# A change to a kernel

A Trainium2 kernel in Tile. Each change is traced through the code before it is run; then its result is given, and at the end why.

## The inputs

From the reference program:

~~~python
kernel_name = 'mk_seq_preln_d4_jaxref_r8_cfc5b4'
~~~

The reference program's inputs, by name, type and shape:

~~~text
L0_attn_x: float32 [1, 2048, 128]
L0_attn_Wqkv: float32 [384, 128]
L0_attn_bqkv: float32 [384]
L0_attn_Wo: float32 [128, 128]
L0_attn_bo: float32 [128]
L0_ffn_w1: float32 [128, 512]
L0_ffn_b1: float32 [512]
L0_ffn_w2: float32 [512, 128]
L0_ffn_b2: float32 [128]
L1_attn_Wq: float32 [128, 16, 64]
L1_attn_bq: float32 [16, 64]
L1_attn_Wk: float32 [128, 16, 64]
L1_attn_bk: float32 [16, 64]
L1_attn_Wv: float32 [128, 16, 64]
L1_attn_bv: float32 [16, 64]
L1_attn_Wo: float32 [16, 64, 128]
L1_attn_bo: float32 [128]
L1_ffn_w_gate: int32 [384, 128]
L1_ffn_w_up: int32 [384, 128]
L1_ffn_w_down: int32 [128, 384]
L2_attn_Wp: float32 [128, 128]
L2_attn_bp: float32 [128]
L2_attn_Wq: float32 [128, 128]
L2_attn_bq: float32 [128]
L2_attn_Wk: float32 [128, 128]
L2_attn_bk: float32 [128]
L2_attn_Wv: float32 [128, 128]
L2_attn_bv: float32 [128]
L2_attn_Wo: float32 [128, 128]
L2_attn_bo: float32 [128]
L2_ffn_router_w: float32 [128, 8]
L2_ffn_router_b: float32 [8]
L2_ffn_expert_w: float32 [8, 128, 128]
L2_ffn_expert_b: float32 [8, 128]
L3_attn_Wk: float32 [32, 128]
L3_attn_Wv: float32 [32, 128]
L3_attn_Wq: float32 [32, 128]
L3_attn_Wo: float32 [128, 32]
L3_attn_ckw: float32 [32, 4]
L3_attn_ckb: float32 [32]
L3_attn_cvw: float32 [32, 4]
L3_attn_cvb: float32 [32]
L3_attn_cqw: float32 [32, 4]
L3_attn_cqb: float32 [32]
L3_attn_mW1: float32 [32, 32]
L3_attn_mW2: float32 [32, 32]
L3_attn_aW: float32 [32, 128]
L3_attn_ab: float32 [32]
L3_attn_eW: float32 [32, 128]
L3_attn_eb: float32 [32]
L3_attn_tW: float32 [32, 128]
L3_attn_tb: float32 [32]
L3_attn_norm_g: float32 [128]
L3_attn_gW: float32 [128, 128]
L3_attn_gb: float32 [128]
L3_ffn_gate_w: float32 [8, 128]
L3_ffn_gate_b: float32 [8]
L3_ffn_w1: float32 [8, 128, 176]
L3_ffn_b1: float32 [8, 176]
L3_ffn_w3: float32 [8, 128, 176]
L3_ffn_b3: float32 [8, 176]
L3_ffn_w2: float32 [8, 176, 128]
L3_ffn_b2: float32 [8, 128]
L3_ffn_sw1: float32 [128, 176]
L3_ffn_sb1: float32 [176]
L3_ffn_sw3: float32 [128, 176]
L3_ffn_sb3: float32 [176]
L3_ffn_sw2: float32 [176, 128]
L3_ffn_sb2: float32 [128]
~~~

## The kernel

This version passes the check below. Parts that the changes do not touch are left out, as marked.

~~~python
from contextlib import ExitStack
import numpy as np
import concourse.bass as bass
import concourse.tile as tile
from concourse import mybir
from concourse._compat import with_exitstack
from concourse.masks import make_identity
F32 = mybir.dt.float32
F32R = mybir.dt.float32r
I32 = mybir.dt.int32
BF = mybir.dt.bfloat16
AF = mybir.ActivationFunctionType
ALU = mybir.AluOpType
AX = mybir.AxisListType
PSUM = bass.MemoryType.PSUM
DRAM = bass.MemoryType.DRAM
N = 2048
D = 128
NG = 4
ISQ8 = 8.0 ** -0.5
def f32(ap):
    return ap.bitcast(F32)
def f32r(ap):
    return ap.bitcast(F32R)
HOLD, FREE = 1, 2
class Stream:
    def __init__(self, gens, rate, queue):
        self.gens, self.rate, self.queue = gens, rate, queue
        self.credit, self.bank, self.free = 0.0, None, False
class Kern:
    def __init__(self, ctx, tc, I, out):
        self.tc, self.nc, self.I, self.out = tc, tc.nc, I, out
        self.ctx = ctx
        self.uid = 0
        self.streams = []
        self.cur = None
        self.held = [None, None]
        self.bank = 0
    def nm(self, s):
        self.uid += 1
        return f"{s}_{self.uid}"
    def add(self, gen, rate=1.0, queue=None):
        for s in self.streams:
            if queue is not None and s.queue == queue:
                s.gens.append(gen)
                return
        self.streams.append(Stream([gen], rate, queue))
    def advance(self, s):
        if s.bank is None and not s.free and all(h is not None for h in self.held):
            return False
        self.cur = s
        try:
            y = next(s.gens[0])
        except StopIteration:
            y = None
            s.gens.pop(0)
            if not s.gens:
                self.streams.remove(s)
        self.cur = None
        s.free = y == FREE
        if y != HOLD and s.bank is not None:
            self.held[s.bank] = None
            s.bank = None
        return True
    def step(self):
        for s in list(self.streams):
            s.credit = min(s.credit + s.rate, 3.0)
            while s.credit >= 1.0 and s.gens and self.advance(s):
                s.credit -= 1.0
    def turn(self):
        for s in list(self.streams):
            self.advance(s)
    def drain(self, only=None):
        while any(only is None or g in only for s in self.streams for g in s.gens):
            self.turn()
    def drain_queue(self, queue):
        while any(s.queue == queue for s in self.streams):
            self.turn()
    def rate(self, queue, rate):
        for s in self.streams:
            if s.queue == queue:
                s.rate = rate
    def pm(self, name):
        s = self.cur
        n = len(self.held)
        free = [(self.bank + 1 + i) % n for i in range(n) if self.held[(self.bank + 1 + i) % n] is None]
        if s is None:
            b = free[0]
        else:
            b = free[0] if free else s.bank
            if s.bank is not None:
                self.held[s.bank] = None
            s.bank = b
            self.held[b] = s
        self.bank = b
        if b < 2:
            return self.ps_m.tile([128, 512], F32, tag=f"m{b}", name=self.nm(name), bufs=1)
        return self.late[b - 2]
    def more_banks(self, name):
        t = [self.ps_s.tile([128, 1024], F32, tag="s", name=f"{name}{i}") for i in range(2)]
        self.late = [t[i][:, 512 * k:512 * k + 512] for i in range(2) for k in range(2)]
        self.held += [None] * 4
    def fewer_banks(self):
        self.held = self.held[:2]
        self.bank = 0
    def split(self, hi, lo, src, act=False):
        nc = self.nc
        if act:
            nc.scalar.copy(hi, src)
        else:
            nc.vector.tensor_copy(hi, src)
        nc.vector.tensor_tensor(lo, src, f32(hi), ALU.subtract)
    def load_split(self, pool, stage, src, n, name, tag="wraw"):
        nc = self.nc
        hi = pool.tile([128, n], F32R, name=name + "_hi")
        lo = pool.tile([128, n], F32R, name=name + "_lo")
        for o in range(0, n, 512):
            m = min(512, n - o)
            raw = stage.tile([128, 512], F32, tag=tag, name=self.nm(name + "_raw"))
            nc.sync.dma_start(raw[:, :m], src[:, o:o + m])
            self.split(hi[:, o:o + m], lo[:, o:o + m], raw[:, :m], act=True)
        return hi, lo
    def mm3(self, out, w, x, start=True, stop=True):
        nc = self.nc
        (wh, wl), (xh, xl) = w, x
        nc.tensor.matmul(out, wh, xh, start=start, stop=False)
        nc.tensor.matmul(out, wh, xl, start=False, stop=False)
        nc.tensor.matmul(out, wl, xh, start=False, stop=stop)
    def g_ln(self, xt, n, pool, hi, lo, xf=None, xbufs=1, act=True, q=""):
        nc = self.nc
        m = 2 if q else 4
        st = pool.tile([128, m, 6], F32, tag="ln_st" + q, name=self.nm("ln_st"))
        mv = pool.tile([128, m, 2], F32, tag="ln_mv" + q, name=self.nm("ln_mv"))
        rs = pool.tile([128, m], F32, tag="ln_rs" + q, name=self.nm("ln_rs"))
        xh = pool.tile([128, m, 128], F32, tag="ln_xh" + q, name=self.nm("ln_xh"), bufs=xbufs)
        for i in range(n):
            nc.vector.bn_stats(st[:, i, :], xt[:, i, :])
        for i in range(n):
            nc.vector.bn_aggr(mv[:, i, :], st[:, i, :])
        nc.vector.tensor_scalar(rs[:, :n], mv[:, :n, 1], 1e-5, None, ALU.add)
        yield
# ... lines 142 to 151 left out
        yield HOLD
        if xf is not None:
            nc.scalar.copy(xf[:, :w], pt[:, :w])
            nc.vector.tensor_copy(hi, pt[:, :w])
            nc.vector.tensor_tensor(lo, xf[:, :w], f32(hi), ALU.subtract)
        else:
            self.split(hi, lo, pt[:, :w], act=act)
        yield
    def setup(self):
        nc, tc, ctx = self.nc, self.tc, self.ctx
        self.cst = ctx.enter_context(tc.tile_pool(name="cst", bufs=1))
        d = self.dram = ctx.enter_context(tc.tile_pool(name="dram", bufs=1, space=DRAM))
        self.ps_s = ctx.enter_context(tc.tile_pool(name="ps_s", bufs=2, space=PSUM))
        self.ps_o = ctx.enter_context(tc.tile_pool(name="ps_o", bufs=1, space=PSUM))
        self.ps_t = ctx.enter_context(tc.tile_pool(name="ps_t", bufs=1, space=PSUM))
        self.ps_m = ctx.enter_context(tc.tile_pool(name="ps_m", bufs=1, space=PSUM))
        self.ident = self.cst.tile([128, 128], F32, name="ident")
        make_identity(nc, self.ident)
        self.cneg = self.cst.tile([128, 4], F32, name="cneg")
        nc.vector.memset(self.cneg, -0.5)
        self.cpos = self.cst.tile([128, 16], F32, name="cpos")
        nc.vector.memset(self.cpos, 0.5)
        self.x2d = d.tile([N, D], F32, name="x2d")
        self.KX = [d.tile([8, 128, 2, 512], F32, name=f"KX{g}") for g in range(NG)]
        self.Vd = [d.tile([512, 1024], F32, name=f"Vd{g}") for g in range(NG)]
        self.QHd = [d.tile([1024, 512], F32, name=f"QHd{g}") for g in range(NG)]
        self.QLd = [d.tile([1024, 512], F32, name=f"QLd{g}") for g in range(NG)]
        self.x3g = d.tile([N, D], F32, name="x3g")
        self.WQK = d.tile([8, 128, 4, 128], F32, name="WQK")
        self.WV = d.tile([2, 128, 2, 512], F32, name="WV")
    def layer0(self):
        nc, tc, I = self.nc, self.tc, self.I
        with ExitStack() as c:
            pw = c.enter_context(tc.tile_pool(name="l0w", bufs=1))
            p1 = c.enter_context(tc.tile_pool(name="l0p1", bufs=1))
            p2 = c.enter_context(tc.tile_pool(name="l0p2", bufs=2))
            xd = I["x"].rearrange("(h p) d -> p h d", p=128)
            x0 = {}
            def load_x(g):
                x0[g] = self.q1.tile([128, 4, 128], F32, name=f"x0_{g}")
                nc.sync.dma_start(x0[g], xd[:, 4 * g:4 * g + 4, :])
            load_x(ORDER[0])
            wqkv = self.load_split(pw, p2, I["p0w"][:, 0:384], 384, "wqkv")
            P0 = pw.tile([128, 396], F32, name="P0")
# ... lines 196 to 199 left out
            xTd = [self.dram.tile([128, 2, 512], F32, name=f"xTd{g}") for g in range(NG)]
            qkvd = self.dram.tile([N, 384], F32, name="qkvd")
            m0 = self.dram.tile([16, 2048], F32, name="m0")
            vtok = p1.tile([128, 16, 128], F32, name="vtok")
            half = p1.tile([1, 16], F32, name="half")
            fi = p1.tile([1, 1], I32, name="fi")
            zero = p1.tile([128, 4, 16], F32, name="zero")
            nc.gpsimd.memset(zero, 0.0)
            xT0 = {}
            def front_norm(g):
                xT0[g] = xT = p2.tile([128, 2, 512], F32R, tag="xT", name=f"xT{g}", bufs=4)
                yield from self.g_ln(x0[g], 4, p2, xT[:, 0], xT[:, 1], xbufs=2)
                nc.sync.dma_start(xTd[g], f32(xT))
            nrm, dg = {}, {}
            def front_head(g, i):
                xT = xT0[g]
                h = 4 * g + i
                if i == 0:
                    nrm[g] = p2.tile([128, 4, 32], F32, tag="nrm", name=f"nrm{g}")
                    dg[g] = p2.tile([128, 4, 16], F32, tag="dg", name=f"dg{g}")
# ... lines 220 to 223 left out
                qt = p2.tile([128, 384], F32, tag="qt", name=f"qt{h}")
# ... lines 225 to 228 left out
                sq = p2.tile([128, 16, 16], F32, tag="sq", name=f"sq{h}")
                nc.scalar.activation(sq, v4[:, :, 0:16], AF.Square)
                qk = p2.tile([128, 16, 8], F32, tag="qk", name=f"qk{h}")
# ... lines 232 to 236 left out
            def front_shift(g):
                bnd = p2.tile([128, 4, 3], F32, tag="bnd", name=f"bnd{g}")
                ball = p2.tile([128, 4, 3], F32, tag="ball", name=f"ball{g}")
# ... lines 240 to 245 left out
                ub = p2.tile([128, 3, 4], F32, tag="ub", name=f"ub{g}")
# ... lines 247 to 252 left out
                mf = p2.tile([128, 4, 16], F32R, tag="mf", name=f"mf{g}")
# ... lines 254 to 256 left out
                if g == ORDER[3]:
                    fl = p1.tile([1, 2], F32, name="fl")
# ... lines 259 to 261 left out
            def front(g):
                for i in range(4):
                    yield from front_head(g, i)
                yield from front_shift(g)
            vaug = []
            for i in range(2):
                va = p1.tile([128, 2, 16, 32], F32, name=f"vaug{i}")
# ... lines 269 to 271 left out
            def stack_part(p, S, xs, u):
                pp = self.pm(f"pp{p}_{u}")
                for k in range(2):
                    jc = slice((2 * u + k) * 128, (2 * u + k) * 128 + 128)
                    self.mm3(pp[:, 256 * k:256 * k + 256], (wqk[0][:, jc], wqk[1][:, jc]), (f32r(xs[:, 0]), f32r(xs[:, 1])))
                yield HOLD
                y = p2.tile([128, 512], F32, tag="sy", name=f"sy{p}_{u}", bufs=1)
                hp = p2.tile([128, 512], F32R, tag="sh", name=f"sh{p}_{u}", bufs=1)
                nc.vector.tensor_tensor(y.rearrange("p (k t) -> p k t", k=2), pp.rearrange("p (k t) -> p k t", k=2), bqk[:, 2 * u:2 * u + 2].unsqueeze(2).to_broadcast([128, 2, 256]), ALU.add)
                nc.vector.tensor_scalar(hp, y, sgn, None, ALU.mult)
                nc.vector.scalar_tensor_tensor(S[:, 2 * u:2 * u + 2].rearrange("p k h t -> p (k h t)"), y, ml, f32(hp), ALU.mult, ALU.add)
                yield
            qkz = {}
            def stacks(p):
                g, q = p // 2, p % 2
                xs = p2.tile([128, 2, 256], F32, tag="xs", name=f"xs{p}", bufs=1)
                nc.sync.dma_start(xs, xTd[g][:, :, 256 * q:256 * q + 256])
                S = p1.tile([128, 8, 2, 128], F32R, tag="S", name=f"S{p}")
                yield
                for u in range(4):
                    yield from stack_part(p, S, xs, u)
                yield from spread(p, S)
            def spread(p, S):
                qz = p2.tile([128, 16, 128], F32, tag="qz", name=f"qz{p}")
                kz = p2.tile([128, 16, 128], F32, tag="kz", name=f"kz{p}")
# ... lines 297 to 316 left out
            def post(p, hf, ob):
                g = p // 2
                if hf == 0:
                    at[p] = p2.tile([128, 2, 16, 8], F32, tag="at", name=f"at{p}")
# ... lines 321 to 324 left out
                rc = p2.tile([128, 4, 4], F32, tag="rc", name=f"rc{p}_{hf}")
# ... lines 326 to 331 left out
                if hf == 0:
                    return
                pt = self.pm(f"att{p}")
                aT = p2.tile([128, 256], F32, tag="aT", name=f"aT{p}", bufs=1)
# ... lines 336 to 343 left out
                yield HOLD
                if g not in x1:
                    x1[g] = x0[g]
                    nc.gpsimd.tensor_tensor(x1[g], x1[g], bo.unsqueeze(1).to_broadcast([128, 4, 128]), ALU.add)
# ... lines 348 to 351 left out
            def ffn(g):
                xt = x1[g]
                xh = self.q1.tile([128, 2, 512], F32R, tag="f_x", name=f"f_x{g}")
                yield from self.g_ln(xt, 4, self.q2, xh[:, 0], xh[:, 1], act=False)
                hT = self.q1.tile([128, 4, 512], F32, tag="f_h", name=f"f_h{g}")
                for ch in range(4):
# ... lines 358 to 375 left out
                if g < 3:
                    nc.sync.dma_start(self.x2d[r:r + 512, :].rearrange("(i p) d -> p i d", p=128), xt)
                else:
                    nc.sync.dma_start(self.x2d[r:r + 384, :].rearrange("(i p) d -> p i d", p=128), xt[:, 0:3])
                    nc.sync.dma_start(self.x2d[r + 384:N, :], xt[0:127, 3, :])
# ... lines 381 to 388 left out
            def flush():
                while pend:
                    pend.pop(0)()
            def attention(p, obs=None):
                qz, kz = qkz[p]
                va = vaug[p % 2]
                step = self.step if obs is None else (lambda: None)
                new = []
                O = {}
                def av(hf, t, E):
                    if t == 0:
                        O[hf] = (self.ps_o, self.ps_t)[hf].tile([128, 512], F32, tag="ot"[hf], name=f"O{p}_{hf}")
# ... lines 401 to 404 left out
                    if t == 15:
                        ob = obs[hf] if obs else p2.tile([128, 512], F32, tag="ob", name=f"ob{p}_{hf}")
# ... lines 407 to 410 left out
                for hf in range(2):
                    for t in range(16):
                        E = []
                        for a in range(2):
                            ps = self.ps_s.tile([128, 1024], F32, tag="s", name=f"s{p}_{hf}_{t}_{a}")
# ... lines 416 to 418 left out
                            e = p2.tile([128, 1024], F32, tag="E", name=f"E{p}_{hf}_{t}_{a}", bufs=5)
# ... lines 420 to 424 left out
                        pend.append(lambda hf=hf, t=t, E=E: av(hf, t, E))
                return new
            pairs = [2 * g + q for g in ORDER for q in range(2)]
            g0 = ORDER[0]
# ... lines 429 to 434 left out
            S = p1.tile([128, 8, 2, 128], F32R, tag="S", name="S_start")
            for gens in ([front_head(g0, 0), front_head(g0, 1)] + [stack_part(pairs[0], S, f32(xT0[g0])[:, :, 0:256], u) for u in range(4)], [front_head(g0, 2), front_head(g0, 3)]):
                for g in gens:
                    self.add(g)
                self.drain()
# ... lines 440 to 452 left out
            P1 = self.q1.tile([128, 900], F32, name="P1")
# ... lines 454 to 486 left out
    def rowmax0(self, qkvd, m0, p1, p2):
        nc, tc = self.nc, self.tc
        with tc.tile_pool(name="rm", bufs=1) as pool, tc.For_i(0, 16, 1) as h:
            t = p2.tile([128, 1, 384], F32, tag="qt", name="rm_t")
            nc.sync.dma_start(t, qkvd.rearrange("(h p) c -> p h c", p=128)[:, bass.ds(h, 1), :])
            qkT = p1.tile([8, 2, 2048], F32, tag="S", name="rm_qkT")
# ... lines 493 to 498 left out
            mx = pool.tile([128, 16, 4], F32, name="rm_mx")
# ... lines 500 to 504 left out
            mm = pool.tile([128, 16], F32, name="rm_mm")
# ... lines 506 to 508 left out
            mr = pool.tile([16, 128], F32R, name="rm_mr")
            nc.vector.tensor_copy(mr, pt[:16, :128])
            nc.sync.dma_start(m0[bass.ds(h, 1), :].rearrange("a (j t) -> (a j) t", j=16), f32(mr))
    def prep_pools(self, c):
        tc, nc = self.tc, self.nc
        self.q1 = c.enter_context(tc.tile_pool(name="l1q1", bufs=1, side="right"))
        self.q2 = c.enter_context(tc.tile_pool(name="l1q2", bufs=2, side="right"))
        P2 = self.q1.tile([128, 1168], F32, name="P2")
# ... lines 517 to 519 left out
        self.bq8 = self.q1.tile([128, 8], F32, name="bq8")
        nc.vector.tensor_scalar(self.bq8, bq, 0.125, None, ALU.mult)
        self.one2 = self.q1.tile([128, 2], F32R, name="one2")
        nc.vector.tensor_copy(self.one2, P2[:, 1040:1042])
        self.nkq = self.q1.tile([128, 2, NG, 8], F32, name="nkq")
        self.ready = [-1] * NG
        self.carry1 = self.q1.tile([128, 2, 1], F32R, name="carry1")
        self.x3T = self.q1.tile([128, 2, 513], F32R, name="x3T")
    def weights1(self):
        nc, I = self.nc, self.I
        for half in range(2):
            for k, (o, s) in enumerate(((1024, 1.0), (0, 0.125))):
                raw = self.q1.tile([128, 512], F32, tag="vs", name=self.nm("w1raw"))
                w = self.q1.tile([128, 2, 512], F32R, tag="wvt", name=self.nm("w1s"))
# ... lines 534 to 542 left out
        for half in range(2):
            raw = self.q1.tile([128, 512], F32, tag="vs", name=self.nm("w1raw"))
            w = self.q1.tile([128, 2, 512], F32R, tag="wvt", name=self.nm("w1s"))
# ... lines 546 to 551 left out
    def proj(self, kq, g, p, w, x, bias):
# ... lines 553 to 556 left out
        h = self.q2.tile([128, 512], F32R, tag="kh", name=f"kh{kq}{g}_{p}")
        l = self.q2.tile([128, 512], F32R, tag="kl", name=f"kl{kq}{g}_{p}")
        sq = self.q2.tile([128, 512], F32R, tag="ksq", name=f"ksq{kq}{g}_{p}", bufs=1)
# ... lines 560 to 563 left out
        if kq == 0:
            for a in range(2):
                rr, ro = slice(64 * a, 64 * a + 64), slice(64 - 64 * a, 128 - 64 * a)
                nc.sync.dma_start(self.KX[g][p, rr, a, :], f32(h)[rr])
                nc.sync.dma_start(self.KX[g][p, ro, a, :], f32(l)[rr])
        else:
            rows = slice(128 * p, 128 * p + 128)
            nc.sync.dma_start(self.QHd[g][rows], f32(h))
# ... lines 572 to 578 left out
    def pair_weights(self, p):
        w = self.q2.tile([128, 4, 128], F32, tag="wqk", name=self.nm("wqkt"))
        self.nc.sync.dma_start(w, self.WQK[p])
        return w
    def l1_prep(self, g, xt):
        nc = self.nc
        xT = self.x3T if g == 3 else self.q1.tile([128, 2, 513], F32R, tag="pxT", name=f"pxT{g}")
        if g == 2:
            self.x2T = xT
        w = self.pair_weights(0)
        yield from self.g_ln(xt, 4, self.q2, xT[:, 0, 1:513], xT[:, 1, 1:513], act=False)
        if g != 3:
            nc.vector.tensor_copy(xT[:, :, 0:1], f32(self.carry1))
        if g == 2:
            nc.vector.tensor_copy(self.x3T[:, :, 0:1], f32(xT)[:, :, 512:513])
        else:
            nc.vector.tensor_copy(self.carry1, f32(xT)[:, :, 512:513])
        xk = (xT[:, 0, 1:513], xT[:, 1, 1:513])
        xq = (xT[:, 0, 0:512], xT[:, 1, 0:512])
        for hf in range(2):
            hc = slice(512 * hf, 512 * hf + 512)
            wv = self.q1.tile([128, 2, 512], F32, tag="wvt", name=f"wvt{g}_{hf}")
            nc.sync.dma_start(wv, self.WV[hf])
            yield
            for i in range(4):
# ... lines 604 to 607 left out
                vs = self.q2.tile([128, 512], F32, tag="kh", name=f"vs{g}_{i}_{hf}")
# ... lines 609 to 619 left out
    def queries(self, g, xT):
        xq = (xT[:, 0, 0:512], xT[:, 1, 0:512])
        w = self.pair_weights(0)
        for p in range(8):
            wn = w
            if p < 7:
                w = self.pair_weights(p + 1)
            yield from self.proj(1, g, p, wn, xq, self.bq8)
    def bound1(self, n):
        nc = self.nc
        p1 = self.q1
        ub = p1.tile([2, 2, 8], F32, tag="ub1", name=f"ub1{n}")
        um = p1.tile([128, 1], F32, tag="um1", name=f"um1{n}")
        u = p1.tile([128, 4], F32, tag="u1", name=f"u1{n}")
        for k in range(2):
            nc.vector.tensor_reduce(ub[:, k], self.nkq[0:2, k, 1 if k and n < NG else 0:n].rearrange("p g h -> p h g"), AX.X, ALU.max)
        nc.vector.tensor_tensor(ub[:, 0], ub[:, 0], ub[:, 1], ALU.mult)
        nc.vector.memset(um, 0.0)
# ... lines 638 to 644 left out
        if n < NG:
            self.nshift = self.cst.tile([128, 1], F32, name="nshift")
            nc.vector.tensor_scalar(self.nshift, u[:, 2:3], -0.5, None, ALU.mult)
            return
        self.gmask = self.cst.tile([128, 1], I32, name="gmask")
        nc.vector.tensor_scalar(u[:, 3:4], u[:, 2:3], 46.0, None, ALU.is_le)
        nc.vector.tensor_scalar(self.gmask, u[:, 3:4], -1.0, 1.0, ALU.mult, ALU.add)
        zt = self.q2.tile([128, 512], F32, tag="kh", name="zt")
# ... lines 653 to 655 left out
    def general_attention(self):
        nc, tc, I = self.nc, self.tc, self.I
        att = self.dram.tile([N, 1024], F32, name="g_att")
        with tc.tile_pool(name="gp1", bufs=1) as p1:
            P3 = p1.tile([128, 1152], F32, name="g_P3")
            nc.sync.dma_start(P3, I["p3"])
            for hd in range(16):
# ... lines 663 to 665 left out
                for nme in "qk":
                    t = p1.tile([64, 2048], F32, tag="g_" + nme, name=f"g_{nme}{hd}")
                    for g in range(NG):
                        c = slice(512 * g, 512 * g + 512)
                        u = p1.tile([64, 512], F32, tag="g_l", name=f"g_{nme}l{hd}_{g}")
                        nc.sync.dma_start(t[:, c], self.QHd[g][64 * hd:64 * hd + 64, :] if nme == "q" else self.KX[g][p, rr, a, :])
                        nc.sync.dma_start(u, self.QLd[g][64 * hd:64 * hd + 64, :] if nme == "q" else self.KX[g][p, ro, a, :])
                        nc.vector.tensor_tensor(t[:, c], t[:, c], u, ALU.add)
                    qk.append(t)
                v = p1.tile([128, 16, 64], F32, tag="g_v", name=f"g_v{hd}")
                for g in range(NG):
                    nc.sync.dma_start(v[:, 4 * g:4 * g + 4], self.Vd[g][:, 64 * hd:64 * hd + 64].rearrange("(c p) f -> p c f", p=128))
                with tc.For_i(0, 16, 1) as sc:
                    q = p1.tile([64, 128], F32, tag="g_qs", name=f"g_qs{hd}")
                    nc.vector.tensor_copy(q, qk[0].rearrange("p (c s) -> p c s", s=128)[:, bass.ds(sc, 1), :].rearrange("p c s -> p (c s)"))
                    E = p1.tile([128, 2048], F32, tag="g_E", name=f"g_E{hd}")
                    m = p1.tile([128, 8], F32, tag="g_m", name=f"g_m{hd}")
                    pss = [self.ps_s.tile([128, 1024], F32, tag="s", name=f"g_s{hd}_{i}") for i in range(2)]
# ... lines 684 to 694 left out
                    ET = p1.tile([128, 2048], F32, tag="g_ET", name=f"g_ET{hd}")
# ... lines 696 to 701 left out
                    po = self.ps_o.tile([128, 512], F32, tag="o", name=f"g_o{hd}")
                    for t in range(16):
                        nc.tensor.matmul(po[:, :64], ET[:, 128 * t:128 * t + 128], v[:, t, :], start=(t == 0), stop=(t == 15))
                    o = p1.tile([128, 64], F32, tag="g_on", name=f"g_on{hd}")
                    nc.vector.tensor_scalar(o, po[:, :64], m[:, 5:6], None, ALU.mult)
                    nc.sync.dma_start(att.rearrange("(c p) f -> p c f", p=128)[:, bass.ds(sc, 1), 64 * hd:64 * hd + 64], o.unsqueeze(1))
            with tc.For_i(0, 16, 1) as sc:
                a = p1.tile([128, 1, 1024], F32, name="g_a")
                x = p1.tile([128, 1, 128], F32, name="g_x")
                nc.sync.dma_start(a, att.rearrange("(c p) f -> p c f", p=128)[:, bass.ds(sc, 1), :])
                nc.sync.dma_start(x, self.x2d.rearrange("(c p) f -> p c f", p=128)[:, bass.ds(sc, 1), :])
                po = self.ps_o.tile([128, 512], F32, tag="o", name="g_po")
                for p in range(8):
                    pt = self.pm(f"g_at{p}")
                    nc.tensor.transpose(pt[:, :128], a[:, 0, 128 * p:128 * p + 128], self.ident)
                    aT = p1.tile([128, 128], F32, tag="g_aT", name=f"g_aT{p}")
# ... lines 718 to 722 left out
    def l1_block(self, b, seq, early=False):
# ... lines 724 to 728 left out
        x3 = p2.tile([128, 4, 128], F32, tag="x3", name=f"x3{b}")
        nc.sync.dma_start(x3[:, :nt], self.x2d[r0:r0 + w, :].rearrange("(i p) d -> p i d", p=128))
        nc.gpsimd.tensor_tensor(x3[:, :nt], x3[:, :nt], self.bo1.unsqueeze(1).to_broadcast([128, nt, 128]), ALU.add)
        S = {}
        def fin(p):
# ... lines 734 to 740 left out
            rc = p2.tile([128, 512], F32, tag="rc", name=f"rc1{b}_{p}", bufs=1)
# ... lines 742 to 751 left out
        def av(p, ts, E):
# ... lines 753 to 759 left out
            m = n // tt
            pool = () if early and p < 2 else (3, 7, 11) if tt == 1 else (3, 5)
            if m == 0:
                s["E"] = E
            elif m == 1:
                nc.vector.tensor_tensor(s["es"], s["E"], E, ALU.add)
            elif m + 1 == pool[0] if pool else False:
                s["E"] = E
            elif m in pool:
                if m == pool[0]:
                    s["esp"] = p2.tile([128, 1024], F32, tag="esp", name=f"esp{b}_{p}", bufs=1)
                nc.gpsimd.tensor_tensor(s["esp"], s["E"] if m == pool[0] else s["esp"], E, ALU.add)
            else:
                nc.vector.tensor_tensor(s["es"], s["es"], E, ALU.add)
            if n + tt == 16:
                s["ob"] = p2.tile([128, 512], F32, tag="on", name=f"on{b}_{p}")
# ... lines 776 to 781 left out
        for p, ts in seq:
            rows = slice(128 * p, 128 * p + 128)
            if p not in S:
                qq = p2.tile([128, 3, 512], F32, tag="qq", name=f"qq{b}_{p}")
# ... lines 786 to 788 left out
                nc.sync.dma_start(qq[:, 2, :w], self.QLd[g][rows, qo:qo + w])
                alt = early and p % 2
                S[p] = dict(qq=qq, n=0, v={}, k={}, O=(self.ps_t if alt else self.ps_o).tile([128, 512], F32, tag="t" if alt else "o", name=f"O1{b}_{p}"),
                            es=p2.tile([128, 1024], F32, tag="es", name=f"es{b}_{p}"))
            s = S[p]
            qq = s["qq"]
            for t in ts:
                u = t // 4
                if u not in s["v"]:
                    while self.ready[u] < p:
                        self.turn()
                    kd = p2.tile([128, 2, 512], F32, tag="kd", name=f"kd{b}_{p}_{u}", bufs=3)
                    vt = p2.tile([128, 4, 128], F32, tag="vt", name=f"vt{b}_{p}_{u}", bufs=3)
# ... lines 802 to 804 left out
            ps = self.ps_s.tile([128, 2, 512], F32, tag="s", name=f"s1{b}_{p}_{ts[0]}")
            for k, t in enumerate(ts):
# ... lines 807 to 809 left out
                for a in range(2):
                    nc.tensor.matmul(ps[:, a, o], f32r(kd[:, a, c]), f32r(qq[:, a, :w]), start=True, stop=False)
                if k == 0:
                    self.step()
                for a in range(2):
                    h = slice(64 * a, 64 * a + 64)
                    nc.tensor.matmul(ps[:, a, o], f32r(kd[h, a, c]), f32r(qq[h, 2, :w]), start=False, stop=True, tile_position=(64 * a, 0))
            E = p2.tile([128, 1024], F32, tag="E", name=f"E1{b}_{p}_{ts[0]}", bufs=5)
            nc.scalar.activation(E, ps.rearrange("p a s -> p (a s)"), AF.Exp, bias=self.nshift)
            self.step()
            if prev is not None:
                av(*prev)
                self.step()
            prev = (p, ts, E)
        av(*prev)
        self.drain_queue("fin")
        return x3
    def select(self, b, x3):
        nc = self.nc
        r0, w = BLOCKS[b]
        nt = w // 128
        xg = self.a2.tile([128, 4, 128], F32, tag="xg", name=f"xg{b}", bufs=1)
        nc.sync.dma_start(xg[:, :nt], self.x3g[r0:r0 + w, :].rearrange("(i p) d -> p i d", p=128))
        nc.vector.copy_predicated(x3[:, :nt], self.gmask.unsqueeze(2).to_broadcast([128, nt, 128]), xg[:, :nt])
    def layer1_on(self, prep):
        nc, tc, I = self.nc, self.tc, self.I
        with ExitStack() as c:
            pw = c.enter_context(tc.tile_pool(name="a1w", bufs=1))
            self.a2 = c.enter_context(tc.tile_pool(name="a1p2", bufs=2))
            P3 = pw.tile([128, 1152], F32, name="P3")
            nc.sync.dma_start(P3, I["p3"])
            self.wo1 = P3[:, 0:1024].rearrange("p (r d) -> p r d", r=8)
            self.bo1 = P3[:, 1024:1152]
            self.ones = pw.tile([128, 64], F32, name="ones64")
            nc.vector.memset(self.ones, 1.0)
            self.tw = c.enter_context(tc.tile_pool(name="tw", bufs=1))
            t0, t1 = [12, 13, 14, 15] + list(range(8)), list(range(8, 12))
            seq = [(p, [t]) for ts in (t0, t1) for p in (0, 1) for t in ts]
            seq += [(p, [t]) for p in range(2, 8) for t in t0 + t1]
            self.rate("ffn", RATE[0])
            self.add(self.tail_weights(), RATE[0], "ffn")
            x3 = self.l1_block(0, seq, True)
            self.drain()
            for _ in self.bound1(4):
                pass
            prep.close()
            rv = nc.values_load(self.gmask[0:1, 0:1], min_val=0, max_val=1)
            with tc.If(rv > 0):
                self.general_attention()
            self.t1 = c.enter_context(tc.tile_pool(name="tp1", bufs=1))
            self.t2 = c.enter_context(tc.tile_pool(name="tp2", bufs=2))
            self.tail_setup()
            for b in range(len(BLOCKS)):
                self.select(b, x3)
                if getattr(self, "upto", 99) == 1:
                    r0, w = BLOCKS[b]
                    nc.sync.dma_start(self.out[r0:r0 + w, :].rearrange("(i p) d -> p i d", p=128), x3[:, :w // 128])
                else:
                    self.add(self.tail(b, x3), RATE[0], "tail")
                if b + 1 < len(BLOCKS):
                    m = 512 // BLOCKS[b + 1][1]
                    x3 = self.l1_block(b + 1, [(p, list(range(t, t + m))) for p in range(8) for t in range(0, 16, m)])
                else:
                    self.more_banks("late")
            k = 0
            while self.streams:
                k += 1
                chain = any(s.queue in ("tail", "mem") for s in self.streams)
                for s in list(self.streams):
                    if not chain or not s.queue.startswith("top") or k % LATE == 0:
                        self.advance(s)
    def tail_weights(self):
        nc, I, tw, q1, q2 = self.nc, self.I, self.tw, self.q1, self.q2
        T = self.T = tw.tile([128, P4.total], F32, name="T")
        nc.sync.dma_start(T, I["p4"])
        SC = float(np.float32(1.0 / 127.0))
        hi, lo = tw.tile([128, 768], F32R, name="wgu_hi"), tw.tile([128, 768], F32R, name="wgu_lo")
        self.WD = tw.tile([128, 384], F32, name="WD")
        for j in range(3):
            raw = q1.tile([128, 512], I32, tag="vs", name=f"WI{j}")
            c = slice(384 * j, 384 * j + 384)
            nc.sync.dma_start(raw[:, :384], I["p5"][:, c])
            yield
            wf = q2.tile([128, 512], F32, tag="kh", name=f"WF{j}") if j < 2 else self.WD
            nc.vector.tensor_copy(wf[:, :384], raw[:, :384])
            yield
            if j < 2:
                nc.vector.tensor_scalar(wf[:, :384], wf[:, :384], SC, None, ALU.mult)
                self.split(hi[:, c], lo[:, c], wf[:, :384])
            else:
                nc.vector.tensor_scalar(wf, wf, SC, 0.5, ALU.mult, ALU.mult)
            yield
        self.wgu = (hi, lo)
        self.wd = self.WD.rearrange("p (c d) -> p c d", c=3)
        o = 0
        split = []
        for nme, n in (("wp", 128), ("l2qkv", 384), ("we", 1024), ("kvq", 128), ("aet", 96), ("gW", 128)):
            hi, lo = tw.tile([128, n], F32R, name=nme + "_hi"), tw.tile([128, n], F32R, name=nme + "_lo")
            for c in range(0, n, 512):
                m = min(512, n - c)
                raw = q1.tile([128, 512], F32, tag="vs", name=self.nm(nme + "_raw"))
                nc.sync.dma_start(raw[:, :m], I["p4w"][:, o + c:o + c + m])
                yield
                self.split(hi[:, c:c + m], lo[:, c:c + m], raw[:, :m])
                yield
            split.append((hi, lo))
            o += n
        self.wp, self.wqkv, self.we, self.wkvq, self.waet, self.wg3 = split
        self.w13d = self.dram.tile([14, 128, 4, 128], F32, name="w13d")
        for q in range(0, 14, 2):
            raw = q1.tile([128, 512], F32, tag="vs", name=f"raw13_{q}")
            sp = q1.tile([128, 2, 512], F32R, tag="wvt", name=f"sp13_{q}")
            nc.sync.dma_start(raw.rearrange("p (q j c) -> p q j c", q=2, j=2), I["p6"][:, q:q + 2])
            yield
            self.split(sp[:, 0], sp[:, 1], raw)
            yield
            for s in range(2):
                for k in range(2):
                    nc.sync.dma_start(self.w13d[q + k].rearrange("p (j s) c -> s p j c", s=2)[s], f32(sp)[:, s].rearrange("p (q j c) -> q p j c", q=2, j=2)[k])
            yield
        w2, w2r = self.W("w2"), self.W("w2r")
        nc.vector.tensor_scalar(w2, w2, 0.5, None, ALU.mult)
        nc.vector.tensor_scalar(w2r, w2r, 0.5, None, ALU.mult)
        yield
        self.w2a = w2.rearrange("p (e d) -> p e d", e=9)
        self.aetb = tw.tile([96, 1], F32, name="aetb")
        nc.vector.tensor_scalar(self.aetb, self.W("aetb")[0:96], 0.5, None, ALU.mult)
        self.xpT = (tw.tile([128, 514], F32R, name="xpTh"), tw.tile([128, 514], F32R, name="xpTl"))
        self.xpw = (tw.tile([128, 2], F32R, name="xpwh"), tw.tile([128, 2], F32R, name="xpwl"))
        ident = self.ident
        self.carry = tw.tile([128, 3], F32, name="carry")
        nc.gpsimd.memset(self.carry, 0.0)
        self.KI = tw.tile([32, 4, 128], F32, name="KI")
        self.QI = tw.tile([32, 4, 96], F32, name="QI")
# ... lines 944 to 947 left out
        for i in range(2):
            t = tw.tile([128, 128], F32, name=f"HI{i}")
            nc.gpsimd.memset(t, 0.0)
            t2 = tw.tile([128, 64], F32, name=f"EE{i}")
# ... lines 952 to 956 left out
    def W(self, name):
        o, n = P4.at[name]
        return self.T[:, o:o + n]
    def tail_setup(self):
        nc, t2 = self.nc, self.t2
        self.x4d = self.dram.tile([N + 1, D], F32, name="x4d")
        st = self.st = {}
        st["s1"] = t2.tile([128, 32], F32, tag="stk1", name="stk1_init")
        st["s2"] = t2.tile([128, 32], F32, tag="stk2", name="stk2_init")
        st["w2n"] = t2.tile([64, 32], F32, tag="w2n", name="w2n_init")
        nc.gpsimd.memset(st["s1"], 0.0)
        nc.gpsimd.memset(st["s2"], 0.0)
        nc.gpsimd.tensor_copy(st["s1"][96:128, :], self.W("mW1T")[96:128])
        nc.gpsimd.tensor_copy(st["s2"][96:128, :], self.W("mW2T")[96:128])
        nc.gpsimd.tensor_copy(st["w2n"][32:64, :], self.W("mW2")[32:64])
    def tail(self, b, x3):
        r0, w = BLOCKS[b]
        for o in range(0, w, 256):
            yield from self.rotated(r0 + o, x3[:, o // 128:o // 128 + 2])
            for i0, n in SEGS[r0 + o]:
                x5 = yield from self.local_attention(r0 + o, i0, n)
                yield from self.top1(i0, n, x5)
                self.add(self.memory(i0, n, x5), RATE[1], "mem")
    def xparts(self, n, q, f=False):
        w = 128 * n
        m = 2 if q == "e" else 1
        hi = self.t1.tile([128, 256], F32R, tag="xTh" + q, name=self.nm("xTh"), bufs=m)
        lo = self.t1.tile([128, 256], F32R, tag="xTl" + q, name=self.nm("xTl"), bufs=m)
        xf = self.t1.tile([128, 256], F32, tag="xTf" + q, name=self.nm("xTf")) if f else None
        return xf, hi[:, :w], lo[:, :w]
    def rotated(self, r0, x3):
        nc, p2 = self.nc, self.t2
        wgu, wd, xpT, xpw, x4d = self.wgu, self.wd, self.xpT, self.xpw, self.x4d
        _, hi, lo = self.xparts(2, "a")
        yield from self.g_ln(x3, 2, p2, hi, lo, q="a")
        h = p2.tile([128, 3, 256], F32, tag="big", name=f"h3_{r0}")
        for ch in range(3):
# ... lines 994 to 998 left out
            th = p2.tile([128, 256], F32, tag="th", name=f"th{r0}_{ch}")
# ... lines 1000 to 1004 left out
        py = self.pm(f"pd{r0}")
# ... lines 1006 to 1015 left out
        yield from self.g_ln(x3, 2, p2, hi, lo, q="a")
# ... lines 1017 to 1022 left out
        xs = p2.tile([128, 256], F32, tag="th", name=f"xps{r0}")
# ... lines 1024 to 1032 left out
    def argmax_onehot(self, q, dst, v, n):
        nc, p2 = self.nc, self.t2
        mx = p2.tile([128, 2], F32, tag="am_mx" + q, name=self.nm("am_mx"))
        eq = p2.tile([128, 2, 8], F32, tag="am_eq" + q, name=self.nm("am_eq"))
        nc.vector.tensor_reduce(mx[:, :n], v, AX.X, ALU.max)
        nc.vector.tensor_tensor(eq[:, :n], v, mx[:, :n].unsqueeze(2).to_broadcast([128, n, 8]), ALU.is_equal)
        yield
        nc.vector.tensor_tensor(eq[:, :n], eq[:, :n], self.W("crev").unsqueeze(1).to_broadcast([128, n, 8]), ALU.mult)
        nc.vector.tensor_reduce(mx[:, :n], eq[:, :n], AX.X, ALU.max)
        nc.vector.tensor_tensor(dst, eq[:, :n], mx[:, :n].unsqueeze(2).to_broadcast([128, n, 8]), ALU.is_equal)
        yield
    def local_attention(self, r0, i0, n):
        nc, p1, p2, wqkv = self.nc, self.t1, self.t2, self.wqkv
        xh, xl = self.xpT
        K3 = p2.tile([128, 2, 3, 128], F32, tag="big", name=f"K3_{i0}")
        V3 = p2.tile([128, 2, 3, 128], F32, tag="big", name=f"V3_{i0}")
        Q = p1.tile([128, 2, 128], F32, tag="Q2", name=f"Q2_{i0}")
        x5 = p2.tile([128, 2, 128], F32, tag="x5", name=f"x5_{i0}", bufs=9)
# ... lines 1051 to 1053 left out
        s = p1.tile([128, 2, 3, 16], F32, tag="s2", name=f"s2_{i0}")
        m = p1.tile([128, 2, 16], F32, tag="m2", name=f"m2_{i0}")
# ... lines 1056 to 1085 left out
        a = p1.tile([128, 2, 128], F32, tag="Q2", name=f"a2_{i0}")
# ... lines 1087 to 1097 left out
        aT = p2.tile([128, 256], F32, tag="th", name=f"aT2_{i0}")
# ... lines 1099 to 1108 left out
        yield
        return x5
    def softmax8(self, q, pr, n, bias=None):
        nc, p2 = self.nc, self.t2
        l = p2.tile([128, 2, 8], F32, tag="sm_l" + q, name=self.nm("sm_l"))
        m = p2.tile([128, 2], F32, tag="sm_m" + q, name=self.nm("sm_m"))
        if bias is not None:
            nc.vector.tensor_tensor(l[:, :n], pr, bias.unsqueeze(1).to_broadcast([128, n, 8]), ALU.add)
        else:
            nc.vector.tensor_copy(l[:, :n], pr)
        nc.vector.tensor_reduce(m[:, :n], l[:, :n], AX.X, ALU.max)
# ... lines 1120 to 1126 left out
        yield
        return l
    def top1(self, i0, n, x5):
        nc, p2, we = self.nc, self.t2, self.we
        xf, hi, lo = self.xparts(n, "a", True)
        yield from self.g_ln(x5, n, p2, hi, lo, xf=xf, q="a")
        pr = self.pm(f"pr{i0}")
        for i in range(n):
            nc.tensor.matmul(pr[:, 8 * i:8 * i + 8], xf[:, 128 * i:128 * i + 128], self.W("rw"), start=True, stop=True)
# ... lines 1136 to 1140 left out
        oh = p2.tile([128, 2, 8], F32, tag="oh", name=f"oh{i0}")
# ... lines 1142 to 1145 left out
        oT = p2.tile([8, 256], F32, tag="oT", name=f"oT{i0}", bufs=1)
# ... lines 1147 to 1168 left out
    def memory(self, i0, n, x6):
# ... lines 1170 to 1176 left out
        yield from self.g_ln(x6, n, p2, hi, lo, q="m")
# ... lines 1178 to 1180 left out
        raw = p1.tile([128, 259], F32, tag="mt", bufs=6, name=f"raw{i0}")
# ... lines 1182 to 1187 left out
        kvq = p1.tile([128, 256], F32, tag="kvq", name=f"kvq{i0}")
        nc.vector.tensor_scalar(kvq[:, :w], raw[:, 0:w], cw[:, 0:1], cb, ALU.mult, ALU.add)
        yield HOLD
        th = p1.tile([96, 256], F32, tag="mt", bufs=6, name=f"th3_{i0}")
        az = p1.tile([96, 256], F32, tag="mt", bufs=6, name=f"az3_{i0}")
# ... lines 1193 to 1205 left out
        eta = p1.tile([128, 256], F32, tag="mt", bufs=6, name=f"eta{i0}")
        dec = p1.tile([128, 256], F32, tag="mt", bufs=6, name=f"dec{i0}")
        X1 = p1.tile([128, 256], F32, tag="mt", bufs=6, name=f"X1_{i0}")
        ce = p1.tile([128, 256], F32, tag="ce", name=f"ce{i0}")
        cc = p1.tile([128, 256], F32, tag="cc", name=f"cc{i0}")
        def ch(ap):
            return ap[:, :w].rearrange("p (c t) -> p c t", t=64)
        nc.gpsimd.memset(X1[64:128, :w], 0.0)
        pme = self.pm(f"pme{i0}")
# ... lines 1215 to 1237 left out
        R1 = p1.tile([128, 4, 64], F32, tag="R1", name=f"R1_{i0}")
        LK = p1.tile([128, 4, 64], F32, tag="LK", name=f"LK{i0}")
# ... lines 1240 to 1251 left out
        RT = p2.tile([32, 256], F32, tag="RT", name=f"RT{i0}", bufs=1)
        SQ = p1.tile([128, 4, 64], F32, tag="SQ", name=f"SQ{i0}")
# ... lines 1254 to 1259 left out
        gt = p2.tile([128, 2, 128], F32, tag="gt", name=f"gt{i0}")
        nc.vector.tensor_tensor(gt[:, :n], pgt[:, :w].rearrange("p (i d) -> p i d", i=n), self.W("gb").unsqueeze(1).to_broadcast([128, n, 128]), ALU.add)
        yield
        for q in range(nch):
# ... lines 1264 to 1267 left out
            pz = self.ps_t.tile([128, 512], F32, tag="t", name="pz" + nm)
            hI = HI[k]
            Z = pz[96:128, 0:64]
            nc.tensor.matmul(Z, s1[96:128, :], kvq[96:128, cs], start=True, stop=True, tile_position=(96, 96))
            yield FREE
            sg = p2.tile([128, 64], F32, tag="sg", name="sg" + nm)
            sp = p2.tile([128, 64], F32, tag="sp", name="sp" + nm)
# ... lines 1275 to 1279 left out
            P = pz[32:64, 64:128]
# ... lines 1281 to 1298 left out
            LH = p2.tile([128, 64], F32, tag="LH", name="LH" + nm)
# ... lines 1300 to 1302 left out
            g = p2.tile([64, 4], F32, tag="g4", name="g4" + nm)
# ... lines 1304 to 1318 left out
            n1 = p2.tile([128, 32], F32, tag="stk1", name="stk1" + nm)
            n2 = p2.tile([128, 32], F32, tag="stk2", name="stk2" + nm)
            nw = p2.tile([64, 32], F32, tag="w2n", name="w2n" + nm)
# ... lines 1322 to 1329 left out
            hq = p2.tile([128, 64], F32, tag="hq", name="hq" + nm)
# ... lines 1331 to 1336 left out
            R2 = p2.tile([128, 64], F32, tag="R2", name="R2" + nm)
# ... lines 1338 to 1343 left out
        ss = p2.tile([128, 2], F32, tag="ss", name=f"ss{i0}")
        po = self.pm(f"po3_{i0}")
        scr = p2.tile([128, 256], F32, tag="scr", name=f"scr{i0}")
# ... lines 1347 to 1363 left out
        yield
        self.add(self.top2(i0, n, x6), RATE[2], "top")
    def top2(self, i0, n, x7):
        nc, p2 = self.nc, self.t2
# ... lines 1368 to 1370 left out
        yield from self.g_ln(x7, n, p2, hi, lo, xf=xf, q="e")
# ... lines 1372 to 1379 left out
        rw = p2.tile([128, 2, 9], F32, tag="rw", name=f"rw{i0}")
        bi = p2.tile([128, 2, 8], F32, tag="bi", name=f"bi{i0}")
        oh = p2.tile([128, 2, 8], F32, tag="oh3", name=f"oh3_{i0}")
        oh2 = p2.tile([128, 2, 8], F32, tag="oh2", name=f"oh32_{i0}")
# ... lines 1384 to 1393 left out
        oT = p2.tile([9, 256], F32, tag="oTe", name=f"oT9{i0}", bufs=1)
# ... lines 1395 to 1406 left out
        for h, qs in enumerate(([0, 2, 4], [1, 3])):
            self.add(self.experts(h, qs, i0, n, x7, hi, lo, rw, done), RATE[2], f"top{h}")
    def experts(self, h, qs, i0, n, x7, hi, lo, rw, done):
        nc, p2 = self.nc, self.t2
        w = 128 * n
        w2a, w2r = self.w2a, self.W("w2r")
        order = [c for q in qs for c in [9 + q, 2 * q] + ([2 * q + 1] if q < 4 else [])]
        pre = {}
        def fetch(k):
            if k < len(order):
                ws = p2.tile([128, 4, 128], F32, tag=f"wst{h}", name=self.nm("wst"))
                nc.sync.dma_start(ws, self.w13d[order[k]])
                pre[order[k]] = ws
        fetch(0)
        def hidden(m, bcol, out):
# ... lines 1422 to 1429 left out
            a = p2.tile([128, 256], F32, tag=f"fa{h}", name=self.nm("fa"))
# ... lines 1431 to 1434 left out
            t = p2.tile([128, 256], F32, tag=f"ft{h}", name=self.nm("ft"))
# ... lines 1436 to 1439 left out
        for q in qs:
            es = [2 * q] + ([2 * q + 1] if q < 4 else [])
            hb = p2.tile([128, 256], F32, tag=f"hb{h}", name=f"hb{i0}_{q}", bufs=1)
            yield from hidden(112 if len(es) == 2 else 48, 9 + q, hb)
            for j, ex in enumerate(es):
                ha = p2.tile([128, 256], F32, tag=f"ha{h}", name=f"ha{i0}_{ex}", bufs=1)
# ... lines 1446 to 1448 left out
                for i in range(n):
                    c = slice(128 * i, 128 * i + 128)
                    nc.tensor.matmul(po[:, c], ha[:, c], w2a[:, ex, :], start=True, stop=False)
                    nc.tensor.matmul(po[:, c], hb[rr, c], w2r[rr, 128 * q:128 * q + 128], start=False, stop=True, tile_position=(64 * j, 0))
                    yield HOLD
                for i in range(n):
# ... lines 1455 to 1457 left out
        done.append(h)
        if len(done) == 2:
            nc.sync.dma_start(self.out[128 * i0:128 * (i0 + n), :].rearrange("(i p) d -> p i d", p=128), x7[:, :n])
BLOCKS = [(0, 512), (512, 512), (1024, 512), (1536, 256), (1792, 256)]
SEGS = {0: [(0, 1)], 256: [(1, 2)], 512: [(3, 2)], 768: [(5, 2)], 1024: [(7, 2)], 1280: [(9, 2)], 1536: [(11, 2)], 1792: [(13, 2), (15, 1)]}
ORDER = [3, 0, 1, 2]
RATE = [1.0, 1.0, 0.35]
LATE = 1
class P4:
    at, total = {}, 0
    @classmethod
    def add(cls, **kw):
        for k, n in kw.items():
            cls.at[k] = (cls.total, n)
            cls.total += n
# ... lines 1473 to 1476 left out
def layers_kernel(ctx: ExitStack, tc: tile.TileContext, I, out: bass.AP, upto=99):
    k = Kern(ctx, tc, I, out)
    k.setup()
    prep = ExitStack()
    k.prep_pools(prep)
    k.layer0()
    if upto == 0:
        tc.nc.sync.dma_start(out, k.x2d)
        prep.close()
        return
    k.upto = upto
    k.layer1_on(prep)
def bc(v):
    v = np.asarray(v).reshape(1, -1)
    return np.broadcast_to(v, (128, v.shape[1]))
def layouts(i):
    L = {}
# ... lines 1494 to 1496 left out
    W = i["L0_attn_Wqkv"]
# ... lines 1498 to 1531 left out
    A = np.zeros((128, P4.total), np.float32)
    def put(name, a, r0=0):
        o, n = P4.at[name]
        a = np.asarray(a)
        A[r0:r0 + a.shape[0], o:o + a.shape[1]] = a
    def rows(a):
        return np.asarray(a).reshape(-1, 1)
    put("bp", rows(i["L2_attn_bp"]))
    put("l2b", bc(np.concatenate([i["L2_attn_bq"], i["L2_attn_bk"], i["L2_attn_bv"]])))
# ... lines 1541 to 1588 left out
    L["p6"] = w13
    return {k: np.ascontiguousarray(v) for k, v in L.items()}
def kernel(**inputs):
    import concourse.bacc as bacc
    from concourse.bass_utils import run_bass_kernel_spmd
    L = layouts({k: np.asarray(v) for k, v in inputs.items()})
    nc = bacc.Bacc("TRN2", target_bir_lowering=False, num_devices=1)
    I = {n: nc.dram_tensor(f"in_{n}_dram", a.shape, mybir.dt.from_np(a.dtype), kind="ExternalInput").ap() for n, a in L.items()}
    out = nc.dram_tensor("out_0_dram", (N, D), F32, kind="ExternalOutput").ap()
    with tile.TileContext(nc) as tc:
        layers_kernel(tc, I, out)
    r = run_bass_kernel_spmd(nc, [{f"in_{n}_dram": a for n, a in L.items()}], core_ids=[0])
    return r.results[0]["out_0_dram"].reshape(1, N, D)
~~~

## The check

Each version is built for the chip and then run in the instruction-level simulator with its race detector on. The run must end, and the outputs must be finite and agree with the reference within bounds. A version can fail by a data race, a semaphore race, a deadlock, NaN or inf, wrong values, a read of memory that it has not written, or a refusal by the build. The simulator fills memory that was never written with NaN and refuses most reads of bytes that still belong to an earlier tile. Tile gives a tile its slot at its first write; tiles of one tag take their slots in the order in which the code first writes them, while other ready work may be reordered; a deadlock over slots is found when the kernel is built. The race detector takes semaphore waits and drains, with what follows from them, as order. Queue order serves between TensorE's matmuls and transposes, except in the row-tile case below; on another engine it does not order a compute instruction's write after an earlier compute instruction's read, whatever the distance. It also counts as data races, when nothing orders them, two engines on one PSUM bank and 32-partition quadrant, reads included; two matmuls from different row tiles of one tiling mode into one bank and quadrant; and two Pool instructions in which different Q7 cores both read or both write the same 16 partitions, the cores being counted from each operand's start partition. A wait on an engine's compute instruction covers its earlier compute instructions. Most reads of SBUF or PSUM bytes last written under another tensor's name are refused, padding included.

## Change 1, to the kernel above

~~~diff
--- before.py
+++ after.py
@@ -36,6 +36,7 @@
         self.cur = None
         self.held = [None, None]
         self.bank = 0
+        self.apart = False
     def nm(self, s):
         self.uid += 1
         return f"{s}_{self.uid}"
@@ -46,7 +47,7 @@
                 return
         self.streams.append(Stream([gen], rate, queue))
     def advance(self, s):
-        if s.bank is None and not s.free and all(h is not None for h in self.held):
+        if s.bank is None and not s.free and all(self.held[i] is not None for i in self.banks(s)):
             return False
         self.cur = s
         try:
@@ -62,6 +63,11 @@
             self.held[s.bank] = None
             s.bank = None
         return True
+    def banks(self, s):
+        n = len(self.held)
+        if n == 2 or s is None or not self.apart:
+            return range(n)
+        return range(2, n) if s.queue.startswith("top") else range(2)
     def step(self):
         for s in list(self.streams):
             s.credit = min(s.credit + s.rate, 3.0)
@@ -83,7 +89,8 @@
     def pm(self, name):
         s = self.cur
         n = len(self.held)
-        free = [(self.bank + 1 + i) % n for i in range(n) if self.held[(self.bank + 1 + i) % n] is None]
+        free = [(self.bank + 1 + i) % n for i in range(n)]
+        free = [i for i in free if i in self.banks(s) and self.held[i] is None]
         if s is None:
             b = free[0]
         else:
@@ -871,12 +878,18 @@
                     x3 = self.l1_block(b + 1, [(p, list(range(t, t + m))) for p in range(8) for t in range(0, 16, m)])
                 else:
                     self.more_banks("late")
-            k = 0
+            self.apart = True
+            while any(h is not None and h.queue.startswith("top") for h in self.held[:2]):
+                for t in self.held[:2]:
+                    if t is not None and t.queue.startswith("top"):
+                        self.advance(t)
+            while any(s.queue in ("tail", "mem") for s in self.streams):
+                for s in list(self.streams):
+                    if s.queue in ("tail", "mem"):
+                        self.advance(s)
             while self.streams:
-                k += 1
-                chain = any(s.queue in ("tail", "mem") for s in self.streams)
                 for s in list(self.streams):
-                    if not chain or not s.queue.startswith("top") or k % LATE == 0:
+                    if s.queue != "top" or all(len(t.gens) < 2 for t in self.streams if t.queue != "top"):
                         self.advance(s)
     def tail_weights(self):
         nc, I, tw, q1, q2 = self.nc, self.I, self.tw, self.q1, self.q2
~~~

### Trace

1. The diff in order:
   - `__init__`: a Python flag `self.apart = False`.
   - `advance`: the all-held test now runs over `self.banks(s)` instead of the whole of `held`.
   - `banks`: all indices when `n == 2`, when `s is None`, or when `apart` is false. Otherwise 2..n-1 for a queue starting with "top", and 0..1 for the rest.
   - `pm`: the free list keeps its rotation but is filtered by `self.banks(s)`.
   - `layer1_on`: the last loop becomes three. The first advances top streams that hold bank 0 or 1, the second runs only "tail" and "mem", and the third runs the rest, with "top" held back while another stream has two or more generators.
   - No shape, pool, tag or semaphore is edited. What changes is the trace order after the last block and the choice among PSUM banks m0, m1 and the four halves of the late "s" tiles.

2. Does anything alter before the last block? With `held` of length 2, `banks` returns `range(2)`, so `pm` and `advance` give their old results. If an earlier part uses `more_banks`, `apart` is still false and `range(n)` comes back. The two free-list lines then filter the same indices in the same order. Identical behaviour up to `self.apart = True`.

3. State at that line. For b = 4 the code does `self.add(self.tail(...))` and then `more_banks("late")`, which makes `held` six long with entries 2..5 None. No advance lies between that and `self.apart = True`, so no tail or mem stream holds a late bank. Could a stream have queue None and break `startswith`? `self.drain()` after block 0 empties the earlier streams, and `drain_queue("fin")` ends each block. The remaining printed queues are tail, mem, top, top0 and top1, all strings.

4. First loop, by hand. Suppose top0 holds bank 0 and tail holds bank 1. `advance(top0)` is not refused, because `s.bank` is 0. If the generator yields HOLD with no `pm`, the next trip advances it again. If it calls `pm`, n = 6 and free = [2, 3, 4, 5], so `held[0]` becomes None and bank 2 is taken. If it yields anything else, `held[0] = None`. Generators are finite, so the loop ends. The slice `self.held[:2]` is a copy, and a stream sits in at most one entry, so no removed stream is advanced twice.

5. Is a bank given up while its contents are still to be read? The line `if s.bank is not None: self.held[s.bank] = None` is old: a generator already loses its previous bank at its next `pm`. Moving from m0 to a late half adds no new loss. The m tile's own reads remain tracked by Tile, which gives the successor its slot only after the accessors are done.

6. Second loop. Only tail and mem run, and each holds at most one of banks 0 and 1. The `advance` test needs both held, which cannot happen for a stream holding none. After FREE, a mem stream may call `pm` holding nothing; tail holds at most one bank, so `free` is non-empty and `b = s.bank` cannot be None. If tail holds 1 and mem holds 0 and mem calls `pm`, free is empty and b = 0, as could occur with two banks in earlier blocks. A tail generator adds to "mem", a mem generator adds to "top"; both queues shrink to nothing. The loop ends.

7. Does postponing every `top2` starve a tile slot? Queued `top2` generators carry only `i0, n, x6`, and x6 is an x5 tile. `SEGS` lists 1+1+1+1+1+1+1+2 = 9 segments, and the tag has `bufs=9`. All nine can live at once, so no tail write waits for a postponed top read.

8. Suspended top streams keep live tiles through the second loop. Printed tags: `g_ln` uses suffix "e" against "a" and "m"; `xparts` likewise; `rw`, `bi`, `oh3`, `oh2`, `oTe` against `oh`, `oT`; experts use `wst{h}`, `fa{h}`, `ft{h}`, `hb{h}`, `ha{h}`. The tail and mem tags `big`, `th`, `mt`, `stk1`, `gt`, `scr` do not appear there. The q arguments of `softmax8` and `argmax_onehot` at their calls are left out and are not guessed at. No printed tag is shared in a way that makes a chain tile wait for a suspended one.

9. Third loop: `rw` and `xTh` + "e" have two slots, while the expert queues can back up. Take segment k running in top0 and top1 with one generator each: "top" runs k+1, whose end appends experts, making both lengths 2. "top" then stops until both expert streams have popped k. Only then is the `rw` tile of k+2 traced, after every reader of k. The two slots are enough. If the loop starts with a longer backlog and a half-run `top2`, the guard pauses it, while top0 and top1 go on because `s.queue != "top"`. The old loop advanced all of them every round, so the new order is the more restrained one.

10. Can the third loop spin for ever? Three streams at most share four banks 2..5, so a stream holding none always finds one free. If the guard blocks "top", some expert stream has work and moves. When the expert streams vanish, `all` over nothing is true and "top" moves. Ends.

11. Late-bank hazards. Each half is 512 fp32, 2 KiB, one bank by the Trainium skill's PSUM page, so different streams occupy different banks. Reuse of a half has a reader in between, and Tile orders that. The experts' matmul with `tile_position=(64 * j, 0)` could put row tiles 0 and 64 in the same bank. The skill says different row tiles may not access one bank together, and queue order does not serve there. The bank is held by `yield HOLD` until the evacuation is emitted; the next use then waits for that reader, which waited for the earlier matmul. Ordered through the reader.

12. Fresh data in the late halves: top streams alone write them now. Is some column read that only tail used to fill? In earlier blocks the same generators ran on newly made m0 and m1 tiles, where an unwritten read would equally be refused; each use writes its own region with start=True before reading. The tiles' names do not change between uses, so no foreign-name read arises.

13. Values: the tail and mem generators keep their own sequence, hence the carried state `st`, `carry`, `x4d`. Each segment's output DMA still needs `len(done) == 2`. Nothing is dropped, since every stream is run until empty.

14. Weighing: no fault followed from any step. The riskiest new access is the postponed top reads of x5 and of the two-slot `rw`/`xTh` tiles, closed by `bufs=9` and by `len(t.gens) < 2`. What remains is the unseen tags in left-out lines. The forecast is that the version passes.

Verdict before the run: it passes the check (chance of passing: 88 in 100).

### Result

The version passed the check.

## Why change 1 passed

A near version deadlocked:

~~~text
DeadlockException: Deadlock detected!
Tile rw13_23621 (needed by I-23657, InstMemset from kernel.py::1402) is waiting for a slot of tag 'rw' of pool 'tp2' (bufs=2); all of that tag's slots are held by rw11_23459, rw9_22086.
Tile wst_1744_23726 (needed by I-23727, InstDMACopy from kernel.py::1429) is waiting for a slot of tag 'wst1' of pool 'tp2' (bufs=2); all of that tag's slots are held by wst_1701_23540, wst_1713_23585.
Tile xTh_1703_23545 (needed by I-23580, InstTensorCopy from kernel.py::162) is waiting for a slot of tag 'xThe' of pool 'tp1' (bufs=2); all of that tag's slots are held by xTh_1496_21782, xTh_1669_23386.
[cut]
~~~

From that version to this one:

~~~diff
--- before.py
+++ after.py
@@ -889,5 +889,7 @@
                         self.advance(s)
             while self.streams:
-                self.turn()
+                for s in list(self.streams):
+                    if s.queue != "top" or all(len(t.gens) < 2 for t in self.streams if t.queue != "top"):
+                        self.advance(s)
     def tail_weights(self):
         nc, I, tw, q1, q2 = self.nc, self.I, self.tw, self.q1, self.q2
~~~

The easiest place to break is the third loop, where `top2` tiles outlive their generator: `experts` takes `rw`, `hi` and `lo` as arguments. `rw` comes from a pool with `bufs=2`, and `xparts` gives `m = 2 if q == "e"`.

The guard `if s.queue != "top" or all(len(t.gens) < 2 for t in self.streams if t.queue != "top")` holds "top" back while top0 or top1 has a second generator queued. Segment k is popped only when its code is fully traced. So in this loop's steady course `top2` of k+2 begins writing after every reader of k has been traced, and two slots suffice.

The near version ran `self.turn()` there, advancing "top" every trip, while the second loop had let `top2` generators pile up. Its message shows three consecutive segments: rw13 waits for `rw`, held by rw11 and rw9. `xThe` shows the same shape, two tiles holding both slots and a third waiting. A `wst1` DMA also waits; the edges that join these waits are not shown, since the message is cut.

The deciding rule comes from the slot statement under "The check", with step 5: tiles of a tag take slots in first-write order, and with all slots held a successor gets one only after a holder's accessors are done. The build found the deadlock, so no program reached a chip. The passing version on a chip: not run.

The trace in hindsight. The forecast was right. Step 9 decided it: lengths reach 2, "top" stops until both expert streams pop k, so `rw` needs two slots. Step 7's count of nine segments against `bufs=9` also holds. 

Step 11 is incomplete: it treats reuse across holds but passes over the full-height `ha` matmul beside the `hb` one in one bank. The change leaves that pair alone. Steps 11 and 12 rest partly on left-out lines about evacuation and reads; step 8 leaves the `softmax8` and `argmax_onehot` suffixes open. The simulator result settles these doubts for the check only. Step 9 calls the new order more restrained but does not say that postponing `top2` creates the backlog which makes the guard necessary.

To carry over. When a change postpones producer generators and later runs them beside the consumers that keep their tiles, count how many segments' tiles can be live in trace order against `bufs`, and find the line that stops the producer from running ahead.
